# A change to a kernel

A Trainium2 kernel in raw Bass. Each change is traced through the code before it is run; then its result is given, and at the end why.

## The inputs

From the reference program:

~~~python
kernel_name = 'mk_decoder_postln_d1_seqx_r8_f72ed7'
~~~

The reference program's inputs, by name, type and shape:

~~~text
x: float32 [16, 64, 128]
ctx_1024: float32 [16, 64, 128]
L0_attn_W1: float32 [128, 384]
L0_attn_b1: float32 [384]
L0_attn_W2: float32 [128, 128]
L0_attn_b2: float32 [128]
L0_xattn_wq: float32 [128, 128]
L0_xattn_bq: float32 [128]
L0_xattn_wk: float32 [128, 128]
L0_xattn_bk: float32 [128]
L0_xattn_wv: float32 [128, 128]
L0_xattn_bv: float32 [128]
L0_xattn_wo: float32 [128, 128]
L0_xattn_bo: float32 [128]
L0_ffn_norm1_w: float32 [128]
L0_ffn_Wq: float32 [128, 128]
L0_ffn_Wk: float32 [128, 32]
L0_ffn_Wv: float32 [128, 32]
L0_ffn_Wo: float32 [128, 128]
L0_ffn_norm2_w: float32 [128]
L0_ffn_router_w: float32 [128, 8]
L0_ffn_router_b: float32 [8]
L0_ffn_W1: float32 [8, 128, 512]
L0_ffn_b1: float32 [8, 512]
L0_ffn_W2: float32 [8, 128, 512]
L0_ffn_b2: float32 [8, 512]
L0_ffn_W3: float32 [8, 512, 128]
L0_ffn_b3: float32 [8, 128]
~~~

## The kernel

This version passes the check below. Parts that the changes do not touch are left out, as marked.

~~~python
from contextlib import ExitStack
import numpy as np
import concourse.bass as bass
from concourse import mybir
F32 = mybir.dt.float32
BF16 = mybir.dt.bfloat16
I32 = mybir.dt.int32
ALU = mybir.AluOpType
ACT = mybir.ActivationFunctionType
AX = mybir.AxisListType
P = 128
D = 128
S = 64
B = 16
NT = B * S // P
HD = 8
NP = 8
FF = 512
NE = 8
SCALE = float(HD) ** -0.5
STAGES = 3
STEPS = STAGES * NT
RT_EXP = 12
LN_EPS = 1e-5
RMS_EPS = 1e-6
NG = 26
NJ = 24
C_ID = 0
C_I2 = C_ID + P
C_MASK = C_I2 + S
C_COS = C_MASK + 512
C_SIN = C_COS + D
C_MA = C_SIN + D
C_M8 = C_MA + 2
C_IOTA = C_M8 + NP
C_TRI = C_IOTA + P
C_J = C_TRI + P
C_K = C_J + NG
C_LT = C_K + NE
C_P = C_LT + NE * NE
C_T = C_P + 1
C_ORD = C_T + 2 * NT
C_END = C_ORD + NE
def decoder_kernel(nc, t_in, consts, out):
    ctx = ExitStack()
    with ctx:
        def sb(name, shape, dt=F32):
            return ctx.enter_context(nc.sbuf_tensor(name, shape, dt))
        def sem(name):
            return ctx.enter_context(nc.semaphore(name))
        bank = [ctx.enter_context(nc.psum_tensor(f"bank{i}", [P, 512], F32)) for i in range(8)]
        ps_score = [bank[0], bank[1]]
        ps_pt = [bank[2], bank[3]]
        ps_xt, ps_qkv, ps_o, ps_y = bank[4], bank[5], bank[6], bank[7]
        ps_v = ps_xt[:, 2 * P:3 * P]
        cst = sb("cst", [P, C_END])
        ident = cst[:, C_ID:C_ID + P]
# ... lines 58 to 62 left out
        ones_bf = sb("ones_bf", [3, P], BF16)
# ... lines 64 to 88 left out
        s_sb = sb("s_sb", [P, 2, 512])
        p_sb = sb("p_sb", [P, 2, 512])
        pt_sb = sb("pt_sb", [P, 2, 512])
# ... lines 92 to 99 left out
        half_neg = sb("half_neg", [P, 1])
        silu_first = sb("silu_first", [P, 1])
        all_in = sb("all_in", [P, 1])
        rope_a = sb("rope_a", [P, D])
        rope_b = sb("rope_b", [P, D])
        sq = sb("sq", [P, D])
        w1 = sb("w1", [P, NE, FF])
        w2 = sb("w2", [P, NE, FF])
        w3 = sb("w3", [P, NE, 4, D])
        rw = sb("rw", [P, NE])
        rb = sb("rb", [P, NE])
        b_raw = sb("b_raw", [NE, 2 * FF + D])
        b_hi = sb("b_hi", [NE, 2 * FF + D], BF16)
        b_mid = sb("b_mid", [NE, 2 * FF + D], BF16)
        b_lo = sb("b_lo", [NE, 2 * FF + D], BF16)
        b_row = sb("b_row", [3, NE, 2 * FF + D], BF16)
        xm = sb("xm", [P, NT, D])
        xmt = sb("xmt", [P, NT, D])
        logit = sb("logit", [P, NT, NE])
        rt = sb("rt", [P, 8, NT, NE])
        rv = sb("rv", [P, 8, NT])
        sel = sb("sel", [P, NT, NE], BF16)
        tri_bf = sb("tri_bf", [P, P], BF16)
        iota_bf = sb("iota_bf", [P, P], BF16)
        all1_bf = sb("all1_bf", [P, P], BF16)
        over = sb("over", [P, NE, NE])
        n_tiles = sb("n_tiles", [P, NE])
        first = sb("first", [P, NE])
        ex_f = sb("ex_f", [1, NJ, NE])
        ex_n = sb("ex_n", [1, NJ])
        quad_f = sb("quad_f", [1, 2, NJ // 2])
        quad_i = sb("quad_i", [1, NJ // 2], I32)
        last_i = sb("last_i", [1, 2], I32)
        dest = sb("dest", [P, NT, NE])
        slot_f = sb("slot_f", [P, 2, NT])
        slot_i = sb("slot_i", [P, 2, NT], I32)
        part_i = sb("part_i", [P, 2, 2 * NT], I32)
        part_f = sb("part_f", [P, 2, 2 * NT])
        lo_hot = sb("lo_hot", [P, 2 * NT, P], BF16)
        hi_hot = sb("hi_hot", [P, 2 * NT, NG])
        hi_p = sb("hi_p", [P, 2 * NT, NG], BF16)
        hi_t = sb("hi_t", [P, 2 * NT, NG], BF16)
        tok_i = sb("tok_i", [P, NG], I32)
        xs = sb("xs", [P, 2, P])
        xgt = sb("xgt", [P, 2, P])
        silu, hh, ht = s_sb, p_sb, pt_sb
        eo = sb("eo", [P, NJ, D])
        yg = k2[:, :, :, :, :].rearrange("q s b p k -> q (s b p k)")[:, 0:2 * NT * D].rearrange(
            "q (c e) -> q c e", e=D)
        acc = xr
        fstats = sb("fstats", [P, NT, 6])
        fmv = sb("fmv", [P, NT, 2])
# ... lines 152 to 160 left out
        in_w3rd = sem("in_w3rd")
        in_moe = sem("in_moe")
# ... lines 163 to 218 left out
        d_ex = sem("d_ex")
        d_xs = sem("d_xs")
# ... lines 221 to 227 left out
        g_yg = [sem(f"g_yg{t}") for t in range(NT)]
        pe_xgt = sem("pe_xgt")
        a_xgt = sem("a_xgt")
        pe_h = sem("pe_h")
        a_silu = sem("a_silu")
        d_hh = sem("d_hh")
        pe_ht = sem("pe_ht")
        a_ht = sem("a_ht")
        pe_e = sem("pe_e")
        d_eo = sem("d_eo")
        d_fin = sem("d_fin")
        xm_d = nc.dram_tensor("xm_scratch", (NT * P, D), F32, kind="Internal").ap()
        y_d = nc.dram_tensor("y_scratch", (NJ * P, D), F32, kind="Internal").ap()
        block = ctx.enter_context(nc.Block())
        def rstd_sum(n):
            return mv[:, n % 2, 0:1]
        def cnt_rs(n):
            return n + 1 if n < NT else (NT + 2 * (n - NT + 1) if n < 2 * NT else 3 * NT + (n - 2 * NT + 1))
        @block.sync
        def _(sp):
            tiles = "(t c) s e -> (c s) t e"
            sp.dma_start(x_tok[:, :, :], t_in["x"].rearrange(tiles, c=2)).then_inc(in_x, 16)
            sp.dma_start(w_raw[:, :], t_in["L0_attn_W1"]).then_inc(in_w, 16)
            sp.dma_start(w_o[:, 0, :], t_in["L0_attn_W2"]).then_inc(in_w, 16)
            b1 = t_in["L0_attn_b1"].rearrange("(h c d) -> c h d", c=3, d=HD)
            for c in range(3):
                sp.dma_start(bias_col[:, 0, c:c + 1], b1[c].rearrange("h (d u) -> h d u", u=1)).then_inc(in_b, 16)
            for c, n in enumerate(("bq", "bk", "bv")):
                sp.dma_start(bias_col[:, 1, c:c + 1],
                             t_in["L0_xattn_" + n].rearrange("(d u) -> d u", u=1)).then_inc(in_b, 16)
            for r, n in ((bias_row[:, 0, :], "L0_attn_b2"), (bias_row[:, 1, :], "L0_xattn_bo"),
                         (w_norm[:, 0, :], "L0_ffn_norm1_w"), (w_norm[:, 1, :], "L0_ffn_norm2_w")):
                sp.dma_start(r, t_in[n].rearrange("(a e) -> a e", a=1).to_broadcast([P, D])).then_inc(in_w3rd, 16)
            sp.dma_start(w_q[:, 2, :], t_in["L0_ffn_Wq"]).then_inc(in_w3rd, 16)
            sp.dma_start(w_o[:, 2, :], t_in["L0_ffn_Wo"]).then_inc(in_w3rd, 16)
            sp.dma_start(wkv_raw[:, 0, :], t_in["L0_ffn_Wk"]).then_inc(in_w3rd, 16)
            sp.dma_start(wkv_raw[:, 1, :], t_in["L0_ffn_Wv"]).then_inc(in_w3rd, 16)
            sp.dma_start(b_raw[:, 0:FF], t_in["L0_ffn_b1"]).then_inc(in_w3rd, 16)
            sp.dma_start(b_raw[:, FF:2 * FF], t_in["L0_ffn_b2"]).then_inc(in_w3rd, 16)
            sp.dma_start(b_raw[:, 2 * FF:], t_in["L0_ffn_b3"]).then_inc(in_w3rd, 16)
            sp.dma_start(c_tok[:, :, :], t_in["ctx_1024"].rearrange(tiles, c=2)).then_inc(in_ctx, 16)
            sp.dma_start(w1[:, :, :], t_in["L0_ffn_W1"].rearrange("e d f -> d e f")).then_inc(in_moe, 16)
            sp.dma_start(w2[:, :, :], t_in["L0_ffn_W2"].rearrange("e d f -> d e f")).then_inc(in_moe, 16)
            for e in range(NE):
                sp.dma_start(w3[:, e, :, :],
                             t_in["L0_ffn_W3"][e].rearrange("(c f) d -> f c d", f=P)).then_inc(in_moe, 16)
            sp.dma_start(rw[:, :], t_in["L0_ffn_router_w"]).then_inc(in_moe, 16)
            sp.dma_start(rb[:, :], t_in["L0_ffn_router_b"].rearrange("(a e) -> a e", a=1)
                         .to_broadcast([P, NE])).then_inc(in_moe, 16)
            sp.wait_ge(c_bparts, 5)
            for k, part in enumerate((b_hi, b_mid, b_lo)):
                sp.dma_start(b_row[k:k + 1, :, :], part[:, :]).then_inc(in_brow, 16)
            sp.wait_ge(c_zero, 7)
            sp.dma_start(y_d.rearrange("(a q) e -> q a e", q=P), eo[:, :, :]).then_inc(y_zero, 16)
            for t in range(NT):
                sp.wait_ge(d_xm, t + 1)
                sp.dma_start(xm_d[t * P:(t + 1) * P, :], xm[:, t, :]).then_inc(xm_out, 16)
            sp.wait_ge(y_zero, 16)
            sp.wait_ge(d_ex, 1)
            last = sp.value_load(last_i[0:1, 0:1], min_val=NT - 1, max_val=NJ // 2 - 1)
            with sp.Fori(0, last + 1) as i:
                sp.wait_ge(d_eo, 2 * i + 2)
                sp.dma_start(y_d.rearrange("(a q) e -> q a e", q=P)[:, bass.ds(i * 2, 2), :],
                             eo[:, bass.ds(i * 2, 2), :]).then_inc(y_out_s, 16)
            for t in range(NT):
                sp.wait_ge(d_fin, t + 1)
                sp.dma_start(out.rearrange(tiles, c=2)[:, t, :], y_out[:, t, :]).then_inc(out_done, 16)
            sp.wait_ge(out_done, 16 * NT)
        MOE_LOADS = 16 * (2 + NE + 2)
        @block.gpsimd
        def _(pool):
            g = nc.gpsimd
            g.memset(half_neg[:, :], -0.5).then_inc(c_half, 1)
            pool.wait_ge(in_cst, 16)
            pool.wait_ge(in_b, 96)
            pool.wait_ge(c_zero, 6)
            for s in range(3):
                for a in range(2):
                    g.tensor_tensor(bias_qa[:, s, a:a + 1], bias_col[:, s, 0:1], mask_a[:, a:a + 1],
                                    ALU.mult).then_inc(c_bqa, 1)
            def first_residual():
                pool.wait_ge(in_x, 16)
                pool.wait_ge(in_w3rd, 16 * 11)
                g.tensor_tensor(res_b[:, 0, :, :], x_tok[:, :, :],
                                bias_row[:, 0:1, :].to_broadcast([P, NT, D]), ALU.add).then_inc(c_resb, 1)
            def late_setup(i):
                if i < 2:
                    r, c = ((rope_c, C_COS), (rope_s, C_SIN))[i]
                    g.tensor_tensor(r[:, :], cst[:, c:c + D], w_norm[:, 0, :], ALU.mult).then_inc(c_rope, 1)
                elif i < 4:
                    g.tensor_copy((w_k, w_v)[i - 2][:, 2, :].rearrange("e (g r d) -> e g r d", r=4, d=HD),
                                  wkv_raw[:, i - 2, :].rearrange("e (g u d) -> e g u d", u=1, d=HD)
                                  .to_broadcast([P, 4, 4, HD])).then_inc(c_wkv, 1)
                else:
                    if i > 4:
                        pool.wait_ge(c_bparts, i - 4)
                    part = (b_hi, b_mid, b_lo)[(i - 4) // 2]
                    if i % 2 == 0:
                        g.tensor_copy(part[:, :], b_raw[:, :]).then_inc(c_bparts, 1)
                    else:
                        g.tensor_tensor(b_raw[:, :], b_raw[:, :], part[:, :], ALU.subtract).then_inc(c_bparts, 1)
            def expand_keys(n):
                pool.wait_ge(a_k, n + 1)
                if n >= 3:
                    pool.wait_ge(pe_s, 2 * (n - 2))
                g.tensor_tensor(
                    k2[:, n % 3, :, :, :],
                    kt[:, n % 2, :].rearrange("c (b u k) -> c b u k", b=2, u=1).to_broadcast([P, 2, NP, S]),
                    mask_p.rearrange("c (v p u) -> c v p u", v=1, u=1).to_broadcast([P, 2, NP, S]),
                    ALU.mult).then_inc(g_k2, 1)
            links = [0]
            def link():
                links[0] += 1
                pool.wait_ge(g_rq, links[0])
            def row_scale(n):
                s, i = n // NT, n % 2
                r = rstd[:, i, :]
                if s < 2:
                    pool.wait_ge(d_mv, n + 1)
                    if n >= 2:
                        pool.wait_ge(d_x, n - 1)
                        if n - 2 >= NT:
                            pool.wait_ge(d_ra, 2 * (n - 2 - NT + 1))
                    g.tensor_scalar(r[:, 0:1], mv[:, i, 1:2], LN_EPS, None, ALU.add).then_inc(g_rq, 1)
                    link()
                    g.tensor_tensor(r[:, 1:2], r[:, 0:1], half_neg[:, :], ALU.pow).then_inc(g_rs, 1)
                    if s == 1:
                        pool.wait_ge(g_rs, cnt_rs(n) - 1)
                        g.tensor_tensor(r[:, 2:3], r[:, 1:2], r[:, 1:2], ALU.mult).then_inc(g_rq, 1)
                        link()
                        g.tensor_tensor(r[:, 2:3], r[:, 2:3], mv[:, i, 1:2], ALU.mult).then_inc(g_rq, 1)
                        link()
                        g.tensor_scalar(r[:, 2:3], r[:, 2:3], RMS_EPS, None, ALU.add).then_inc(g_rq, 1)
                        link()
                        g.tensor_tensor(r[:, 3:4], r[:, 2:3], half_neg[:, :], ALU.pow).then_inc(g_rs, 1)
# ... lines 363 to 370 left out
            def add_bias(n):
                if n < NT:
                    pool.wait_ge(d_x, n + 1)
                    g.tensor_tensor(res_b[:, 1, n, :], x1[:, n, :], bias_row[:, 1, :], ALU.add).then_inc(c_resb, 1)
            def last_scale(a, b):
                pool.wait_ge(d_fmv, b)
                g.tensor_scalar(frstd[:, a:b, 0], fmv[:, a:b, 1], LN_EPS, None, ALU.add).then_inc(g_feps, 1)
                pool.wait_ge(g_feps, 1 if a == 0 else 2)
                g.tensor_tensor(frstd[:, a:b, 1], frstd[:, a:b, 0], half_neg[:, :].to_broadcast([P, b - a]),
                                ALU.pow).then_inc(g_frs, 1)
# ... lines 381 to 414 left out
        def _(pe):
            mm = nc.tensor.matmul
            def turn(o, i, idn):
                return mm(o, i, idn, start=True, stop=True, is_transpose=True)
# ... lines 419 to 452 left out
            def scores(n, b):
                m, i = 2 * n + b, n % 3
                if b == 0:
                    pe.wait_ge(a_q, 2 * (n + 1))
                    pe.wait_ge(g_k2, n + 1)
                if m >= 2:
                    pe.wait_ge(d_s, m - 1)
                mm(ps_score[b][:, :], ident_bf[:, :], mask_bf[:, :], start=True, stop=False)
                mm(ps_score[b][:, :], q2[:, i, b, :, :].rearrange("c a q -> c (a q)"),
                   k2[:, i, b, :, :].rearrange("c p k -> c (p k)"), start=False, stop=True).then_inc(pe_s, 1)
            def turn_p(n, b):
                m = 2 * n + b
                pe.wait_ge(a_p, m + 1)
                if m >= 2:
                    pe.wait_ge(a_pt, m - 1)
                for j in range(4):
                    k = turn(ps_pt[b][:, j * P:(j + 1) * P], p_sb[:, b, j * P:(j + 1) * P], ident)
                k.then_inc(pe_pt, 1)
            def values(n, b):
                m, i = 2 * n + b, n % 4
                pe.wait_ge(a_pt, m + 1)
                if b == 0:
                    pe.wait_ge(d_v, 4 * (n + 1))
                    if n >= 1:
                        pe.wait_ge(d_o, 2 * n)
                for j in range(4):
                    c = b * 136 + j * 34
                    k = mm(ps_o[:, c:c + 34], pt_sb[:, b, j * P:(j + 1) * P],
                           vbd[:, i, b, j, :, :].rearrange("k p c -> k (p c)"), start=True, stop=True)
                k.then_inc(pe_o, 1)
            def turn_o(n):
                i = n % 2
                pe.wait_ge(d_o, 2 * (n + 1))
                if n >= 1:
                    pe.wait_ge(d_res, n)
                for b in range(2):
                    k = mm(ps_y[:, b * S:(b + 1) * S], o_sb[:, i, b, :, :, :].rearrange("q p a d -> q (p a d)"),
                           fold2, start=True, stop=True)
                k.then_inc(pe_ot, 1)
            def out_proj(n):
                s, i = n // NT, n % 2
                pe.wait_ge(a_ot, n + 1)
                mm(ps_y[:, P:2 * P], ot_sb[:, i, :], w_o[:, s, :], start=True, stop=True).then_inc(pe_y, 1)
            def route_turn(h):
                for t in range(4 * h, 4 * h + 4):
                    pe.wait_ge(d_xm, t + 1)
                    k = turn(ps_pt[h][:, (t % 4) * P:(t % 4 + 1) * P], xm[:, t, :], ident)
                k.then_inc(pe_rt_turn, 1)
            def route_logits(h):
                pe.wait_ge(a_rt_copy, h + 1)
                pe.wait_ge(in_moe, MOE_LOADS)
                for t in range(4 * h, 4 * h + 4):
                    k = mm(ps_qkv[:, t * NE:(t + 1) * NE], xmt[:, t, :], rw[:, :], start=True, stop=True)
                k.then_inc(pe_lg, 1)
# ... lines 507 to 534 left out
                    out_proj(it - 2)
                if it == STEPS:
                    route_turn(0)
            route_turn(1)
            route_logits(0)
            route_logits(1)
            ps_rank, ps_count, ps_tok = bank[6][:, 0:NT * NE], bank[6][:, NT * NE:NT * NE + NE], bank[7][:, 0:NG]
            pe.wait_ge(d_sel, 1)
            pe.wait_ge(c_hot, 3)
            mm(ps_rank, tri_bf[:, :], sel[:, :, :].rearrange("q t e -> q (t e)"), start=True, stop=False)
            for t in range(NT - 1):
                u = NT - 1 - t
                mm(bank[6][:, (t + 1) * NE:NT * NE], all1_bf[:, :],
# ... lines 548 to 552 left out
            for c in range(2 * NT):
                pe.wait_ge(d_hot, 3 + c)
                mm(ps_tok, lo_hot[:, c, :], hi_p[:, c, :], start=(c == 0), stop=False)
                k = mm(ps_tok, lo_hot[:, c, :], hi_t[:, c, :], start=False, stop=(c == 2 * NT - 1))
            k.then_inc(pe_tok, 1)
            ps_h1, ps_h2 = [bank[0], bank[2]], [bank[1], bank[3]]
            ps_ht, ps_e, ps_xgt = bank[4], [bank[5], bank[6]], bank[7]
            def turn_slots():
                for u in range(2):
                    k = turn(ps_xgt[:, u * P:(u + 1) * P], xs[:, u, :], ident)
                k.then_inc(pe_xgt, 1)
            def up(u, e):
                for dst, w, c in ((ps_h1, w1, 0), (ps_h2, w2, FF)):
                    mm(dst[u][:, :], xgt[:, u, :], w[:, bass.ds(e, 1), :].rearrange("d a f -> d (a f)"),
                       start=True, stop=False)
                    mm(dst[u][:, :], ones_bf[:, :],
                       b_row[:, bass.ds(e, 1), c:c + FF].rearrange("d a f -> d (a f)"),
                       start=False, stop=True).then_inc(pe_h, 1)
            def turn_h(u):
                for c in range(4):
                    k = turn(ps_ht[:, c * P:(c + 1) * P], hh[:, u, c * P:(c + 1) * P], ident)
                k.then_inc(pe_ht, 1)
            def down(u, e):
                dst = ps_e[u][:, 0:D]
                for c in range(4):
                    mm(dst, ht[:, u, c * P:(c + 1) * P], w3[:, bass.ds(e, 1), c, :].rearrange("d a f -> d (a f)"),
                       start=(c == 0), stop=False)
                mm(dst, ones_bf[:, :], b_row[:, bass.ds(e, 1), 2 * FF:2 * FF + D].rearrange("d a f -> d (a f)"),
                   start=False, stop=True).then_inc(pe_e, 1)
            def experts_of(i):
                w = pe.value_load(quad_i[0:1, bass.ds(i, 1)], min_val=0, max_val=NE ** 4 - 1)
                return tuple(pe.snap((w >> 3 * k) & 7) for k in range(4))
            pe.wait_ge(in_brow, 48)
            pe.wait_ge(in_moe, MOE_LOADS)
            pe.wait_ge(d_ex, 1)
            pe.wait_ge(d_tok, 1)
            ea, eb, _, _ = experts_of(0)
            last = pe.value_load(last_i[0:1, 0:1], min_val=NT - 1, max_val=NJ // 2 - 1)
            pe.wait_ge(d_xs, 1)
            turn_slots()
            pe.wait_ge(a_xgt, 2)
            up(0, ea)
            pe.wait_ge(d_xs, 2)
            turn_slots()
            up(1, eb)
            pe.wait_ge(d_hh, 1)
            turn_h(0)
            with pe.Fori(0, last) as i:
                before_a, before_b, ea, eb = experts_of(i)
                pe.wait_ge(a_xgt, 2 * i + 3)
                up(0, ea)
                pe.wait_ge(d_hh, 2 * i + 2)
                pe.wait_ge(a_ht, 2 * i + 1)
                turn_h(1)
                pe.wait_ge(d_xs, i + 3)
                pe.wait_ge(a_xgt, 2 * i + 4)
                turn_slots()
                down(0, before_a)
                up(1, eb)
                pe.wait_ge(a_ht, 2 * i + 2)
                down(1, before_b)
                pe.wait_ge(d_hh, 2 * i + 3)
                turn_h(0)
            _, _, ea, eb = experts_of(last - 1)
            pe.wait_ge(d_hh, 2 * last + 2)
            pe.wait_ge(a_ht, 2 * last + 1)
            turn_h(1)
            down(0, ea)
            pe.wait_ge(a_ht, 2 * last + 2)
            down(1, eb)
        @block.scalar
        def _(act):
            A = nc.scalar.activation
            act.dma_start(cst[:, :], consts).then_inc(in_cst, 16)
            for c, n in enumerate(("wq", "wk", "wv", "wo")):
                act.dma_start(wx_raw[:, c, :], t_in["L0_xattn_" + n]).then_inc(in_wx, 16)
            def copy_xt(n):
                act.wait_ge(pe_xt, n + 1)
                if n >= 2:
                    act.wait_ge(pe_qkv, n - 1)
                w = 2 if n // NT == 1 else 1
                A(xt[:, n % 2, 0:w, :].rearrange("c x t -> c (x t)"), ps_xt[:, 0:w * P], ACT.Copy).then_inc(a_xt, 1)
            def copy_qk(n):
                s, i = n // NT, n % 2
# ... lines 637 to 641 left out
                if n >= 3:
                    act.wait_ge(pe_s, 2 * (n - 2))
                A(kt[:, i, :], ps_qkv[:, P:2 * P], ACT.Identity, bias=bias_col[:, s, 1:2]).then_inc(a_k, 1)
                for a in range(2):
                    A(q2[:, n % 3, :, a, :], ps_qkv[:, 0:P].rearrange("c (b q) -> c b q", b=2), ACT.Identity,
                      bias=bias_qa[:, s, a:a + 1], scale=mask_a[:, a:a + 1]).then_inc(a_q, 1)
            def exponent(n, b):
                m = 2 * n + b
                act.wait_ge(d_s, m + 1)
                if m >= 2:
                    act.wait_ge(pe_pt, m - 1)
                A(p_sb[:, b, :], s_sb[:, b, :], ACT.Exp, scale=SCALE).then_inc(a_p, 1)
            def copy_pt(n, b):
                m = 2 * n + b
                act.wait_ge(pe_pt, m + 1)
                if m >= 2:
                    act.wait_ge(pe_o, m - 1)
                A(pt_sb[:, b, :], ps_pt[b][:, :], ACT.Copy).then_inc(a_pt, 1)
            def copy_ot(n):
                s = n // NT
                act.wait_ge(pe_ot, n + 1)
                if n >= 2:
                    act.wait_ge(pe_y, n - 1)
                A(ot_sb[:, n % 2, :], ps_y[:, 0:P], ACT.Identity, bias=bias_col[:, s, 2:3]).then_inc(a_ot, 1)
            def square(n):
                t = n - 2 * NT
                act.wait_ge(d_res, n + 1)
                if t >= 1:
                    act.wait_ge(a_sq, t)
                if t >= 2:
                    act.wait_ge(g_rs, cnt_rs(n - 2))
                A(sq[:, :], h3[:, t, :], ACT.Square, accum_out=mv[:, n % 2, 0:1]).then_inc(a_sq, 1)
# ... lines 674 to 698 left out
            for h in range(2):
                act.wait_ge(pe_rt_turn, h + 1)
                A(xmt[:, 4 * h:4 * h + 4, :].rearrange("c t q -> c (t q)"), ps_pt[h][:, :], ACT.Copy).then_inc(a_rt_copy, 1)
            act.wait_ge(d_rt, RT_EXP)
            A(rv[:, 3, :], rv[:, 2, :], ACT.Exp).then_inc(a_rt, 1)
            act.wait_ge(c_half, 1)
            A(silu_first[:, :], half_neg[:, :], ACT.Silu)
            ps_h1 = [bank[0], bank[2]]
            def copy_slots(u):
                A(xgt[:, u, :], bank[7][:, u * P:(u + 1) * P], ACT.Copy).then_inc(a_xgt, 1)
            def gate(u):
                A(silu[:, u, :], ps_h1[u][:, :], ACT.Silu).then_inc(a_silu, 1)
            def copy_ht(u):
                A(ht[:, u, :], bank[4][:, :], ACT.Copy).then_inc(a_ht, 1)
            act.wait_ge(pe_xgt, 1)
            copy_slots(0)
            copy_slots(1)
            act.wait_ge(pe_h, 1)
            gate(0)
            act.wait_ge(pe_xgt, 2)
            act.wait_ge(pe_h, 2)
            copy_slots(0)
            act.wait_ge(pe_h, 3)
            gate(1)
            act.wait_ge(pe_h, 4)
            copy_slots(1)
            act.wait_ge(pe_ht, 1)
            copy_ht(0)
            act.wait_ge(d_ex, 1)
            last = act.value_load(last_i[0:1, 0:1], min_val=NT - 1, max_val=NJ // 2 - 1)
            with act.Fori(0, last) as i:
                act.wait_ge(pe_h, 4 * i + 5)
                act.wait_ge(d_hh, 2 * i + 1)
                gate(0)
                act.wait_ge(pe_ht, 2 * i + 2)
                copy_ht(1)
                act.wait_ge(pe_xgt, i + 3)
                copy_slots(0)
                act.wait_ge(pe_h, 4 * i + 7)
                act.wait_ge(d_hh, 2 * i + 2)
                gate(1)
                act.wait_ge(pe_h, 4 * i + 8)
                copy_slots(1)
                act.wait_ge(pe_ht, 2 * i + 3)
                copy_ht(0)
            act.wait_ge(pe_ht, 2 * last + 2)
            copy_ht(1)
        @block.vector
        def _(dve):
            v = nc.vector
            def row_max(n, b):
                m = 2 * n + b
                dve.wait_ge(pe_s, m + 1)
                if m >= 2:
                    dve.wait_ge(d_s, m - 1)
                v.tensor_reduce(smax[:, b, :], ps_score[b][:, :].rearrange("q (p k) -> q p k", k=S),
                                AX.X, ALU.max).then_inc(d_mx, 1)
            def minus_max(n, b):
                m = 2 * n + b
                dve.wait_ge(d_mx, m + 1)
                if m >= 2:
                    dve.wait_ge(a_p, m - 1)
                v.tensor_tensor(s_sb[:, b, :].rearrange("q (p k) -> q p k", k=S),
                                ps_score[b][:, :].rearrange("q (p k) -> q p k", k=S),
                                smax[:, b, :].rearrange("q (p u) -> q p u", u=1).to_broadcast([P, NP, S]),
                                ALU.subtract).then_inc(d_s, 1)
            def copy_v(n):
                i = n % 4
                dve.wait_ge(pe_qkv, n + 1)
                if n == 0:
                    dve.wait_ge(c_zero, 6)
                if n >= 4:
                    dve.wait_ge(pe_o, 2 * (n - 3))
                for b in range(2):
                    for p2 in range(2):
                        v.tensor_copy(vbd[p2 * S:(p2 + 1) * S, i, b, :, p2, 0:16],
                                      ps_v[b * S:(b + 1) * S, :]
                                      .rearrange("k (j p c) -> k j p c", p=2, c=16)[:, :, p2, :]).then_inc(d_v, 1)
            def norm_o(n):
# ... lines 778 to 787 left out
                for a in range(2):
                    q = slice(a * S, (a + 1) * S)
                    v.tensor_tensor(o_sb[q, i, :, :, a, :], o[q, :, :, a * HD:(a + 1) * HD],
                                    rsum[q, i, :].rearrange("q (b p u) -> q b p u", b=2, u=1)
                                    .to_broadcast([S, 2, NP, HD]), ALU.mult).then_inc(d_o, 1)
            def add_res(n):
                s, t, i = n // NT, n % NT, n % 2
# ... lines 795 to 868 left out
            def link(ins):
                chain[0] += 1
                ins.then_inc(d_rt, 1)
                dve.wait_ge(d_rt, chain[0])
# ... lines 873 to 875 left out
            def bc(ap):
                return ap.rearrange("q (t u) -> q t u", u=1).to_broadcast(full)
            dve.wait_ge(in_moe, MOE_LOADS)
            v.tensor_tensor(lg, ps_qkv[:, 0:NT * NE].rearrange("q (t e) -> q t e", e=NE),
                            rb[:, :].rearrange("q (u e) -> q u e", u=1).to_broadcast(full),
                            ALU.add).then_inc(d_lg, 1)
            dve.wait_ge(d_lg, 1)
            order = cst[:, C_ORD:C_ORD + NE].rearrange("q (u e) -> q u e", u=1).to_broadcast(full)
            def pick(src, vmax, one_hot):
                link(v.tensor_reduce(vmax, src, AX.X, ALU.max))
                link(v.tensor_tensor(rt[:, 0, :, :], src, bc(vmax), ALU.is_equal))
                link(v.tensor_tensor(rt[:, 1, :, :], rt[:, 0, :, :], order, ALU.mult))
                link(v.tensor_reduce(rv[:, 7, :], rt[:, 1, :, :], AX.X, ALU.max))
                link(v.tensor_tensor(one_hot, rt[:, 1, :, :], bc(rv[:, 7, :]), ALU.is_equal))
# ... lines 890 to 893 left out
            assert chain[0] == RT_EXP, chain
            v.tensor_tensor(sel[:, :, :], rt[:, 2, :, :], rt[:, 4, :, :], ALU.add).then_inc(d_sel, 1)
            dve.wait_ge(pe_rank, 1)
            pairs8 = [P, NE, NE]
            def rows(c, n):
                return cst[:, c:c + n].rearrange("q (u e) -> q u e", u=1)
# ... lines 900 to 920 left out
            link(v.tensor_tensor(hi_hot[:, :, :], rows(C_J, NG).to_broadcast(hot),
                                 part_f[:, 1, :].rearrange("q (c u) -> q c u", u=1).to_broadcast(hot), ALU.is_equal))
            v.tensor_scalar(hi_p[:, :, :], hi_hot[:, :, :], cst[:, C_P:C_P + 1], None, ALU.mult).then_inc(d_hot, 1)
            v.tensor_tensor(hi_t[:, :, :], hi_hot[:, :, :],
                            cst[:, C_T:C_T + 2 * NT].rearrange("q (c u) -> q c u", u=1).to_broadcast(hot),
                            ALU.mult).then_inc(d_hot, 1)
            dve.wait_ge(c_hot, 3)
            for c in range(2 * NT):
                v.tensor_scalar(lo_hot[:, c, :], iota_bf[:, :], part_f[:, 0, c:c + 1], None,
                                ALU.is_equal).then_inc(d_hot, 1)
            dve.wait_ge(pe_tok, 1)
            v.tensor_copy(tok_i[:, :], bank[7][:, 0:NG]).then_inc(d_tok, 1)
            ex = [1, NJ, NE]
            link(v.tensor_tensor(ex_f[:, :, :], first[0:1, :].rearrange("q (u e) -> q u e", u=1).to_broadcast(ex),
                                 cst[0:1, C_J:C_J + NJ].rearrange("q (j u) -> q j u", u=1).to_broadcast(ex), ALU.is_le))
            link(v.tensor_reduce(ex_n[:, :], ex_f[:, :, :], AX.X, ALU.add))
            link(v.tensor_scalar(ex_n[:, :], ex_n[:, :], -1.0, None, ALU.add))
            ex_pair = ex_n[:, :].rearrange("o (i u) -> o i u", u=2)
            link(v.scalar_tensor_tensor(quad_f[:, 0, :], ex_pair[:, :, 1], float(NE), ex_pair[:, :, 0],
                                        ALU.mult, ALU.add))
            link(v.scalar_tensor_tensor(quad_f[:, 1, 0:NJ // 2 - 1], quad_f[:, 0, 1:NJ // 2], float(NE * NE),
                                        quad_f[:, 0, 0:NJ // 2 - 1], ALU.mult, ALU.add))
            link(v.tensor_copy(quad_i[:, 0:NJ // 2 - 1], quad_f[:, 1, 0:NJ // 2 - 1]))
            link(v.scalar_tensor_tensor(last_i[:, 1:2], first[0:1, NE - 1:NE], -1.0, n_tiles[0:1, NE - 1:NE],
                                        ALU.add, ALU.add))
            v.tensor_scalar(last_i[:, 0:1], last_i[:, 1:2], 1, None, ALU.logical_shift_right).then_inc(d_ex, 1)
            dve.wait_ge(a_rt, 1)
            link(v.tensor_scalar(rv[:, 4, :], rv[:, 3, :], 1.0, None, ALU.add))
            link(v.reciprocal(rv[:, 5, :], rv[:, 4, :]))
            link(v.tensor_tensor(rv[:, 6, :], rv[:, 3, :], rv[:, 5, :], ALU.mult))
            ps_h2, ps_e = [bank[1], bank[3]], [bank[5], bank[6]]
            def take_slots(j):
                v.tensor_scalar(xs[:, :, :], xg[:, bass.ds(j, 2), :], 0.0, None, ALU.add).then_inc(d_xs, 1)
            def hidden(u):
                v.tensor_tensor(hh[:, u, :], ps_h2[u][:, :], silu[:, u, :], ALU.mult).then_inc(d_hh, 1)
            def keep_out(u, j):
                v.tensor_scalar(eo[:, bass.ds(j, 1), :].rearrange("q a e -> q (a e)"), ps_e[u][:, 0:D],
                                0.0, None, ALU.add).then_inc(d_eo, 1)
            dve.wait_ge(g_gather, 32)
            take_slots(0)
            dve.wait_ge(g_gather, 64)
            dve.wait_ge(pe_xgt, 1)
            take_slots(2)
            for u in range(2):
                dve.wait_ge(a_silu, u + 1)
                dve.wait_ge(pe_h, 2 * u + 2)
                hidden(u)
            dve.wait_ge(y_zero, 16)
            dve.wait_ge(d_ex, 1)
            last = dve.value_load(last_i[0:1, 0:1], min_val=NT - 1, max_val=NJ // 2 - 1)
            with dve.Fori(0, last) as i:
                dve.wait_ge(g_gather, 32 * i + 96)
                dve.wait_ge(pe_xgt, i + 2)
                take_slots(2 * i + 4)
                dve.wait_ge(a_silu, 2 * i + 3)
                dve.wait_ge(pe_h, 4 * i + 6)
                dve.wait_ge(pe_ht, 2 * i + 1)
                hidden(0)
                dve.wait_ge(pe_e, 2 * i + 1)
                keep_out(0, 2 * i)
                dve.wait_ge(pe_e, 2 * i + 2)
                keep_out(1, 2 * i + 1)
                dve.wait_ge(a_silu, 2 * i + 4)
                dve.wait_ge(pe_h, 4 * i + 8)
                dve.wait_ge(pe_ht, 2 * i + 2)
                hidden(1)
            for u in range(2):
                dve.wait_ge(pe_e, 2 * last + 1 + u)
                keep_out(u, 2 * last + u)
            fin = [2 * NT]
            def step(ins):
                fin[0] += 1
                ins.then_inc(d_st, 1)
                dve.wait_ge(d_st, fin[0])
            def normalise(t):
                dve.wait_ge(g_frs, 1 if t < NT - 1 else 2)
                v.tensor_scalar(y_out[:, t, :], acc[:, t, :], fmv[:, t, 0:1], frstd[:, t, 1:2],
                                ALU.subtract, ALU.mult).then_inc(d_fin, 1)
            dve.wait_ge(c_base, NT)
            for t in range(NT):
# ... lines 1001 to 1036 left out
def kernel(**inputs):
# ... lines 1038 to 1040 left out
    arrays, t_in = {}, {}
    for name, a in inputs.items():
        a = np.ascontiguousarray(a)
        arrays["in_" + name] = a
        t_in[name] = nc.dram_tensor("in_" + name, a.shape, mybir.dt.from_np(a.dtype), kind="ExternalInput").ap()
    arrays["in_consts"] = _consts()
    consts = nc.dram_tensor("in_consts", (P, C_END), F32, kind="ExternalInput").ap()
    out = nc.dram_tensor("out", (B, S, D), F32, kind="ExternalOutput").ap()
# ... lines 1049 to 1052 left out
~~~

## The check

Each version is built for the chip and then run in the instruction-level simulator with its race detector on. The run must end, and the outputs must be finite and agree with the reference within bounds. A version can fail by a data race, a semaphore race, a deadlock, NaN or inf, wrong values, a read of memory that it has not written, or a refusal by the build. The simulator fills memory that was never written with NaN and refuses most reads of bytes that still belong to an earlier tile.

## Change 1, to the kernel above

~~~diff
--- before.py
+++ after.py
@@ -23,6 +23,7 @@
 RT_EXP = 12
 LN_EPS = 1e-5
 RMS_EPS = 1e-6
+UP = 2 * FF + 2 * 4
 NG = 26
 NJ = 24
 C_ID = 0
@@ -103,16 +104,17 @@
         rope_a = sb("rope_a", [P, D])
         rope_b = sb("rope_b", [P, D])
         sq = sb("sq", [P, D])
-        w1 = sb("w1", [P, NE, FF])
-        w2 = sb("w2", [P, NE, FF])
+        w_up = sb("w_up", [P, NE, UP])
+        w_now = sb("w_now", [P, 2, UP])
+        bt_raw = sb("bt_raw", [NE * 4, 2, P])
         w3 = sb("w3", [P, NE, 4, D])
         rw = sb("rw", [P, NE])
         rb = sb("rb", [P, NE])
-        b_raw = sb("b_raw", [NE, 2 * FF + D])
-        b_hi = sb("b_hi", [NE, 2 * FF + D], BF16)
-        b_mid = sb("b_mid", [NE, 2 * FF + D], BF16)
-        b_lo = sb("b_lo", [NE, 2 * FF + D], BF16)
-        b_row = sb("b_row", [3, NE, 2 * FF + D], BF16)
+        b_raw = sb("b_raw", [NE, D])
+        b_hi = sb("b_hi", [NE, D], BF16)
+        b_mid = sb("b_mid", [NE, D], BF16)
+        b_lo = sb("b_lo", [NE, D], BF16)
+        b_row = sb("b_row", [3, NE, D], BF16)
         xm = sb("xm", [P, NT, D])
         xmt = sb("xmt", [P, NT, D])
         logit = sb("logit", [P, NT, NE])
@@ -125,10 +127,11 @@
         over = sb("over", [P, NE, NE])
         n_tiles = sb("n_tiles", [P, NE])
         first = sb("first", [P, NE])
-        ex_f = sb("ex_f", [1, NJ, NE])
-        ex_n = sb("ex_n", [1, NJ])
-        quad_f = sb("quad_f", [1, 2, NJ // 2])
+        ex_f = sb("ex_f", [1, NG, NE])
+        ex_n = sb("ex_n", [1, NG])
+        quad_f = sb("quad_f", [1, 2, NG // 2])
         quad_i = sb("quad_i", [1, NJ // 2], I32)
+        pair_i = sb("pair_i", [1, NG // 2], I32)
         last_i = sb("last_i", [1, 2], I32)
         dest = sb("dest", [P, NT, NE])
         slot_f = sb("slot_f", [P, 2, NT])
@@ -142,7 +145,7 @@
         tok_i = sb("tok_i", [P, NG], I32)
         xs = sb("xs", [P, 2, P])
         xgt = sb("xgt", [P, 2, P])
-        silu, hh, ht = s_sb, p_sb, pt_sb
+        silu, ht = s_sb, pt_sb
         eo = sb("eo", [P, NJ, D])
         yg = k2[:, :, :, :, :].rearrange("q s b p k -> q (s b p k)")[:, 0:2 * NT * D].rearrange(
             "q (c e) -> q c e", e=D)
@@ -231,8 +234,9 @@
         pe_h = sem("pe_h")
         a_silu = sem("a_silu")
         d_hh = sem("d_hh")
-        pe_ht = sem("pe_ht")
-        a_ht = sem("a_ht")
+        pe_bt = sem("pe_bt")
+        a_bt = sem("a_bt")
+        d_w = sem("d_w")
         pe_e = sem("pe_e")
         d_eo = sem("d_eo")
         d_fin = sem("d_fin")
@@ -262,12 +266,12 @@
             sp.dma_start(w_o[:, 2, :], t_in["L0_ffn_Wo"]).then_inc(in_w3rd, 16)
             sp.dma_start(wkv_raw[:, 0, :], t_in["L0_ffn_Wk"]).then_inc(in_w3rd, 16)
             sp.dma_start(wkv_raw[:, 1, :], t_in["L0_ffn_Wv"]).then_inc(in_w3rd, 16)
-            sp.dma_start(b_raw[:, 0:FF], t_in["L0_ffn_b1"]).then_inc(in_w3rd, 16)
-            sp.dma_start(b_raw[:, FF:2 * FF], t_in["L0_ffn_b2"]).then_inc(in_w3rd, 16)
-            sp.dma_start(b_raw[:, 2 * FF:], t_in["L0_ffn_b3"]).then_inc(in_w3rd, 16)
+            sp.dma_start(b_raw[:, :], t_in["L0_ffn_b3"]).then_inc(in_w3rd, 16)
             sp.dma_start(c_tok[:, :, :], t_in["ctx_1024"].rearrange(tiles, c=2)).then_inc(in_ctx, 16)
-            sp.dma_start(w1[:, :, :], t_in["L0_ffn_W1"].rearrange("e d f -> d e f")).then_inc(in_moe, 16)
-            sp.dma_start(w2[:, :, :], t_in["L0_ffn_W2"].rearrange("e d f -> d e f")).then_inc(in_moe, 16)
+            sp.dma_start(w_up[:, :, 0:FF], t_in["L0_ffn_W1"].rearrange("e d f -> d e f")).then_inc(in_moe, 16)
+            sp.dma_start(w_up[:, :, FF:2 * FF], t_in["L0_ffn_W2"].rearrange("e d f -> d e f")).then_inc(in_moe, 16)
+            for k, n in enumerate(("b1", "b2")):
+                sp.dma_start(bt_raw[:, k, :], t_in["L0_ffn_" + n].rearrange("e (c f) -> (e c) f", f=P)).then_inc(in_moe, 16)
             for e in range(NE):
                 sp.dma_start(w3[:, e, :, :],
                              t_in["L0_ffn_W3"][e].rearrange("(c f) d -> f c d", f=P)).then_inc(in_moe, 16)
@@ -293,7 +297,7 @@
                 sp.wait_ge(d_fin, t + 1)
                 sp.dma_start(out.rearrange(tiles, c=2)[:, t, :], y_out[:, t, :]).then_inc(out_done, 16)
             sp.wait_ge(out_done, 16 * NT)
-        MOE_LOADS = 16 * (2 + NE + 2)
+        MOE_LOADS = 16 * (2 + 2 + NE + 2)
         @block.gpsimd
         def _(pool):
             g = nc.gpsimd
@@ -307,7 +311,7 @@
                                     ALU.mult).then_inc(c_bqa, 1)
             def first_residual():
                 pool.wait_ge(in_x, 16)
-                pool.wait_ge(in_w3rd, 16 * 11)
+                pool.wait_ge(in_w3rd, 16 * 9)
                 g.tensor_tensor(res_b[:, 0, :, :], x_tok[:, :, :],
                                 bias_row[:, 0:1, :].to_broadcast([P, NT, D]), ALU.add).then_inc(c_resb, 1)
             def late_setup(i):
@@ -538,6 +542,9 @@
             route_turn(1)
             route_logits(0)
             route_logits(1)
+            for k in range(2):
+                m = turn(ps_pt[0][:, k * 32:(k + 1) * 32], bt_raw[:, k, :], ident[0:NE * 4, 0:NE * 4])
+            m.then_inc(pe_bt, 1)
             ps_rank, ps_count, ps_tok = bank[6][:, 0:NT * NE], bank[6][:, NT * NE:NT * NE + NE], bank[7][:, 0:NG]
             pe.wait_ge(d_sel, 1)
             pe.wait_ge(c_hot, 3)
@@ -556,29 +563,26 @@
                 k = mm(ps_tok, lo_hot[:, c, :], hi_t[:, c, :], start=False, stop=(c == 2 * NT - 1))
             k.then_inc(pe_tok, 1)
             ps_h1, ps_h2 = [bank[0], bank[2]], [bank[1], bank[3]]
-            ps_ht, ps_e, ps_xgt = bank[4], [bank[5], bank[6]], bank[7]
+            ps_e, ps_xgt = [bank[5], bank[6]], bank[7]
             def turn_slots():
                 for u in range(2):
                     k = turn(ps_xgt[:, u * P:(u + 1) * P], xs[:, u, :], ident)
                 k.then_inc(pe_xgt, 1)
-            def up(u, e):
-                for dst, w, c in ((ps_h1, w1, 0), (ps_h2, w2, FF)):
-                    mm(dst[u][:, :], xgt[:, u, :], w[:, bass.ds(e, 1), :].rearrange("d a f -> d (a f)"),
-                       start=True, stop=False)
-                    mm(dst[u][:, :], ones_bf[:, :],
-                       b_row[:, bass.ds(e, 1), c:c + FF].rearrange("d a f -> d (a f)"),
-                       start=False, stop=True).then_inc(pe_h, 1)
-            def turn_h(u):
+            def up(u):
+                for dst, o in ((ps_h1, 0), (ps_h2, FF)):
+                    for c in range(4):
+                        k = mm(dst[u][:, c * P:(c + 1) * P], w_now[:, u, o + c * P:o + (c + 1) * P], xgt[:, u, :],
+                               start=True, stop=True)
+                    k.then_inc(pe_h, 1)
+            def down(u, e, done):
+                dst = ps_e[u][:, 0:D]
+                mm(dst, ones_bf[:, :], b_row[:, bass.ds(e, 1), :].rearrange("d a f -> d (a f)"),
+                   start=True, stop=False)
                 for c in range(4):
-                    k = turn(ps_ht[:, c * P:(c + 1) * P], hh[:, u, c * P:(c + 1) * P], ident)
-                k.then_inc(pe_ht, 1)
-            def down(u, e):
-                dst = ps_e[u][:, 0:D]
-                for c in range(4):
-                    mm(dst, ht[:, u, c * P:(c + 1) * P], w3[:, bass.ds(e, 1), c, :].rearrange("d a f -> d (a f)"),
-                       start=(c == 0), stop=False)
-                mm(dst, ones_bf[:, :], b_row[:, bass.ds(e, 1), 2 * FF:2 * FF + D].rearrange("d a f -> d (a f)"),
-                   start=False, stop=True).then_inc(pe_e, 1)
+                    pe.wait_ge(d_hh, done + c + 1)
+                    k = mm(dst, ht[:, u, c * P:(c + 1) * P], w3[:, bass.ds(e, 1), c, :].rearrange("d a f -> d (a f)"),
+                           start=False, stop=(c == 3))
+                k.then_inc(pe_e, 1)
             def experts_of(i):
                 w = pe.value_load(quad_i[0:1, bass.ds(i, 1)], min_val=0, max_val=NE ** 4 - 1)
                 return tuple(pe.snap((w >> 3 * k) & 7) for k in range(4))
@@ -586,40 +590,36 @@
             pe.wait_ge(in_moe, MOE_LOADS)
             pe.wait_ge(d_ex, 1)
             pe.wait_ge(d_tok, 1)
-            ea, eb, _, _ = experts_of(0)
+            ea, _, _, _ = experts_of(0)
             last = pe.value_load(last_i[0:1, 0:1], min_val=NT - 1, max_val=NJ // 2 - 1)
             pe.wait_ge(d_xs, 1)
             turn_slots()
+            pe.wait_ge(a_xgt, 1)
+            pe.wait_ge(d_w, 1)
+            up(0)
+            pe.wait_ge(d_xs, 2)
             pe.wait_ge(a_xgt, 2)
-            up(0, ea)
-            pe.wait_ge(d_xs, 2)
             turn_slots()
-            up(1, eb)
-            pe.wait_ge(d_hh, 1)
-            turn_h(0)
+            pe.wait_ge(d_w, 2)
+            up(1)
+            down(0, ea, 0)
             with pe.Fori(0, last) as i:
-                before_a, before_b, ea, eb = experts_of(i)
+                _, before_b, ea, _ = experts_of(i)
                 pe.wait_ge(a_xgt, 2 * i + 3)
-                up(0, ea)
-                pe.wait_ge(d_hh, 2 * i + 2)
-                pe.wait_ge(a_ht, 2 * i + 1)
-                turn_h(1)
+                pe.wait_ge(d_w, 2 * i + 3)
+                pe.wait_ge(d_hh, 8 * i + 4)
+                up(0)
+                down(1, before_b, 8 * i + 4)
                 pe.wait_ge(d_xs, i + 3)
                 pe.wait_ge(a_xgt, 2 * i + 4)
                 turn_slots()
-                down(0, before_a)
-                up(1, eb)
-                pe.wait_ge(a_ht, 2 * i + 2)
-                down(1, before_b)
-                pe.wait_ge(d_hh, 2 * i + 3)
-                turn_h(0)
-            _, _, ea, eb = experts_of(last - 1)
-            pe.wait_ge(d_hh, 2 * last + 2)
-            pe.wait_ge(a_ht, 2 * last + 1)
-            turn_h(1)
-            down(0, ea)
-            pe.wait_ge(a_ht, 2 * last + 2)
-            down(1, eb)
+                pe.wait_ge(d_w, 2 * i + 4)
+                up(1)
+                pe.wait_ge(d_eo, 2 * i + 1)
+                down(0, ea, 8 * i + 8)
+            _, _, _, eb = experts_of(last - 1)
+            pe.wait_ge(d_eo, 2 * last)
+            down(1, eb, 8 * last + 4)
         @block.scalar
         def _(act):
             A = nc.scalar.activation
@@ -703,13 +703,17 @@
             A(rv[:, 3, :], rv[:, 2, :], ACT.Exp).then_inc(a_rt, 1)
             act.wait_ge(c_half, 1)
             A(silu_first[:, :], half_neg[:, :], ACT.Silu)
+            act.wait_ge(pe_bt, 1)
+            A(w_up[:, :, 2 * FF:UP].rearrange("f e (k c) -> f k e c", k=2),
+              ps_pt[0][:, 0:2 * NE * 4].rearrange("f (k e c) -> f k e c", k=2, c=4), ACT.Copy).then_inc(a_bt, 1)
             ps_h1 = [bank[0], bank[2]]
             def copy_slots(u):
                 A(xgt[:, u, :], bank[7][:, u * P:(u + 1) * P], ACT.Copy).then_inc(a_xgt, 1)
             def gate(u):
-                A(silu[:, u, :], ps_h1[u][:, :], ACT.Silu).then_inc(a_silu, 1)
-            def copy_ht(u):
-                A(ht[:, u, :], bank[4][:, :], ACT.Copy).then_inc(a_ht, 1)
+                for c in range(4):
+                    k = A(silu[:, u, c * P:(c + 1) * P], ps_h1[u][:, c * P:(c + 1) * P], ACT.Silu,
+                          bias=w_now[:, u, 2 * FF + c:2 * FF + c + 1])
+                    k.then_inc(a_silu, 1)
             act.wait_ge(pe_xgt, 1)
             copy_slots(0)
             copy_slots(1)
@@ -722,27 +726,20 @@
             gate(1)
             act.wait_ge(pe_h, 4)
             copy_slots(1)
-            act.wait_ge(pe_ht, 1)
-            copy_ht(0)
             act.wait_ge(d_ex, 1)
             last = act.value_load(last_i[0:1, 0:1], min_val=NT - 1, max_val=NJ // 2 - 1)
             with act.Fori(0, last) as i:
                 act.wait_ge(pe_h, 4 * i + 5)
-                act.wait_ge(d_hh, 2 * i + 1)
+                act.wait_ge(d_hh, 8 * i + 4)
                 gate(0)
-                act.wait_ge(pe_ht, 2 * i + 2)
-                copy_ht(1)
                 act.wait_ge(pe_xgt, i + 3)
+                act.wait_ge(pe_h, 4 * i + 6)
                 copy_slots(0)
                 act.wait_ge(pe_h, 4 * i + 7)
-                act.wait_ge(d_hh, 2 * i + 2)
+                act.wait_ge(d_hh, 8 * i + 8)
                 gate(1)
                 act.wait_ge(pe_h, 4 * i + 8)
                 copy_slots(1)
-                act.wait_ge(pe_ht, 2 * i + 3)
-                copy_ht(0)
-            act.wait_ge(pe_ht, 2 * last + 2)
-            copy_ht(1)
         @block.vector
         def _(dve):
             v = nc.vector
@@ -930,14 +927,15 @@
                                 ALU.is_equal).then_inc(d_hot, 1)
             dve.wait_ge(pe_tok, 1)
             v.tensor_copy(tok_i[:, :], bank[7][:, 0:NG]).then_inc(d_tok, 1)
-            ex = [1, NJ, NE]
+            ex = [1, NG, NE]
             link(v.tensor_tensor(ex_f[:, :, :], first[0:1, :].rearrange("q (u e) -> q u e", u=1).to_broadcast(ex),
-                                 cst[0:1, C_J:C_J + NJ].rearrange("q (j u) -> q j u", u=1).to_broadcast(ex), ALU.is_le))
+                                 cst[0:1, C_J:C_J + NG].rearrange("q (j u) -> q j u", u=1).to_broadcast(ex), ALU.is_le))
             link(v.tensor_reduce(ex_n[:, :], ex_f[:, :, :], AX.X, ALU.add))
             link(v.tensor_scalar(ex_n[:, :], ex_n[:, :], -1.0, None, ALU.add))
             ex_pair = ex_n[:, :].rearrange("o (i u) -> o i u", u=2)
             link(v.scalar_tensor_tensor(quad_f[:, 0, :], ex_pair[:, :, 1], float(NE), ex_pair[:, :, 0],
                                         ALU.mult, ALU.add))
+            link(v.tensor_copy(pair_i[:, :], quad_f[:, 0, :]))
             link(v.scalar_tensor_tensor(quad_f[:, 1, 0:NJ // 2 - 1], quad_f[:, 0, 1:NJ // 2], float(NE * NE),
                                         quad_f[:, 0, 0:NJ // 2 - 1], ALU.mult, ALU.add))
             link(v.tensor_copy(quad_i[:, 0:NJ // 2 - 1], quad_f[:, 1, 0:NJ // 2 - 1]))
@@ -951,42 +949,64 @@
             ps_h2, ps_e = [bank[1], bank[3]], [bank[5], bank[6]]
             def take_slots(j):
                 v.tensor_scalar(xs[:, :, :], xg[:, bass.ds(j, 2), :], 0.0, None, ALU.add).then_inc(d_xs, 1)
-            def hidden(u):
-                v.tensor_tensor(hh[:, u, :], ps_h2[u][:, :], silu[:, u, :], ALU.mult).then_inc(d_hh, 1)
+            def load_up(u, e):
+                v.tensor_copy(w_now[:, u, :], w_up[:, bass.ds(e, 1), :].rearrange("d a f -> d (a f)")).then_inc(d_w, 1)
+            def pair_of(i):
+                w = dve.value_load(pair_i[0:1, bass.ds(i, 1)], min_val=0, max_val=NE ** 2 - 1)
+                return dve.snap(w & 7), dve.snap((w >> 3) & 7)
+            def hidden(u, done):
+                for c in range(4):
+                    dve.wait_ge(a_silu, done + c + 1)
+                    v.scalar_tensor_tensor(ht[:, u, c * P:(c + 1) * P], ps_h2[u][:, c * P:(c + 1) * P],
+                                           w_now[:, u, 2 * FF + 4 + c:2 * FF + 5 + c], silu[:, u, c * P:(c + 1) * P],
+                                           ALU.add, ALU.mult).then_inc(d_hh, 1)
             def keep_out(u, j):
                 v.tensor_scalar(eo[:, bass.ds(j, 1), :].rearrange("q a e -> q (a e)"), ps_e[u][:, 0:D],
                                 0.0, None, ALU.add).then_inc(d_eo, 1)
+            dve.wait_ge(in_moe, MOE_LOADS)
+            dve.wait_ge(a_bt, 1)
+            dve.wait_ge(d_ex, 1)
+            ea, eb = pair_of(0)
+            load_up(0, ea)
+            load_up(1, eb)
             dve.wait_ge(g_gather, 32)
             take_slots(0)
             dve.wait_ge(g_gather, 64)
             dve.wait_ge(pe_xgt, 1)
             take_slots(2)
-            for u in range(2):
-                dve.wait_ge(a_silu, u + 1)
-                dve.wait_ge(pe_h, 2 * u + 2)
-                hidden(u)
+            ea, eb = pair_of(1)
+            dve.wait_ge(pe_h, 2)
+            hidden(0, 0)
+            dve.wait_ge(d_hh, 4)
+            load_up(0, ea)
+            dve.wait_ge(pe_h, 4)
+            hidden(1, 4)
+            dve.wait_ge(d_hh, 8)
+            load_up(1, eb)
             dve.wait_ge(y_zero, 16)
-            dve.wait_ge(d_ex, 1)
             last = dve.value_load(last_i[0:1, 0:1], min_val=NT - 1, max_val=NJ // 2 - 1)
+            dve.wait_ge(pe_e, 1)
+            keep_out(0, 0)
             with dve.Fori(0, last) as i:
+                ea, eb = pair_of(i + 2)
                 dve.wait_ge(g_gather, 32 * i + 96)
                 dve.wait_ge(pe_xgt, i + 2)
                 take_slots(2 * i + 4)
-                dve.wait_ge(a_silu, 2 * i + 3)
                 dve.wait_ge(pe_h, 4 * i + 6)
-                dve.wait_ge(pe_ht, 2 * i + 1)
-                hidden(0)
                 dve.wait_ge(pe_e, 2 * i + 1)
-                keep_out(0, 2 * i)
+                hidden(0, 8 * i + 8)
+                dve.wait_ge(d_hh, 8 * i + 12)
+                load_up(0, ea)
                 dve.wait_ge(pe_e, 2 * i + 2)
                 keep_out(1, 2 * i + 1)
-                dve.wait_ge(a_silu, 2 * i + 4)
                 dve.wait_ge(pe_h, 4 * i + 8)
-                dve.wait_ge(pe_ht, 2 * i + 2)
-                hidden(1)
-            for u in range(2):
-                dve.wait_ge(pe_e, 2 * last + 1 + u)
-                keep_out(u, 2 * last + u)
+                hidden(1, 8 * i + 12)
+                dve.wait_ge(d_hh, 8 * i + 16)
+                load_up(1, eb)
+                dve.wait_ge(pe_e, 2 * i + 3)
+                keep_out(0, 2 * i + 2)
+            dve.wait_ge(pe_e, 2 * last + 2)
+            keep_out(1, 2 * last + 1)
             fin = [2 * NT]
             def step(ins):
                 fin[0] += 1
~~~

### Trace

1. Hunks in order.
   - UP = 1032.
   - w1 and w2 become w_up [P,8,1032]; w_now [P,2,1032] and bt_raw [32,2,128] are new; the b_* buffers shrink to D.
   - ex_f, ex_n and quad_f go to NG; pair_i [1,13] is new; hh is gone.
   - Semaphores pe_ht and a_ht are out; pe_bt, a_bt and d_w are in.
   - Loads change, and so do MOE_LOADS and the in_w3rd wait.
   - PE: bias transposes into bank 2, an up that yields [f, token], a down with the bias first, and a new loop.
   - ACT: a bias copy into w_up, a gate in 4 chunks, no copy_ht.
   - DVE: pair_i, load_up, a 4-chunk hidden into ht, keep_out moved in the order.

2. Space and load counts. b_row alone falls from 18432 to 2048 bytes per partition, while w_now adds 8256, bt_raw 1024 and w_up 256, so the total shrinks. In_moe receives W1, W2, b1, b2, eight W3, rw and rb: 14 loads, 224, equal to MOE_LOADS. In_w3rd receives 4+2+2+1 = 9, equal to `16 * 9`. Waits in the unseen part of project cannot be checked.

3. Do the bias columns land correctly? bt_raw row is e*4+c. The transpose of [32,128] with a 32x32 identity gives [128,32] at columns k*32. ACT reads "(k e c)" and writes "f e (k c)", so b1 chunk c sits at 2*FF+c and b2 at 2*FF+4+c. These match gate and hidden. Bank 2 was last read by the xmt copy; route_logits waited a_rt_copy and in_moe before these turns. Bank 2 is next written by up(1), after d_w 2, which DVE raises only after `dve.wait_ge(a_bt, 1)`. Closed.

4. The arithmetic of up and down. lhsT = w_now[d, f chunk] and rhs = xgt[d, token] give [f, token]. Each chunk is one start/stop matmul. A later start clears the bank's bits but not its data, as the Trainium skill's PSUM page says, and nothing accumulates here. The ht chunk [f, token] is then legal as lhsT against w3[f, d]. The bias matmul opens the bank 5 or 6 group and the others add. The hidden operands are one PSUM tensor, one SBUF tensor and a [P,1] SBUF scalar, all starting at partition 0, which is legal for VectorE.

5. Indices. quad_f has 13 pairs, and pair_i[i+2] with last at most 11 reaches 12, in range. The value is at most 7*8+7 = 63. quad_i[0:11] is written, and experts_of reaches 10. xg slices reach 2*10+4+2 = 26. pair_i is linked before d_ex, which DVE waits for.

6. w_now. DVE loads tiles 0, 1, 2, 3 (d_w 1..4), then in trip i tiles 2i+4 and 2i+5 (d_w 2i+5, 2i+6). PE trip i needs tile 2i+2 and waits 2i+3, then tile 2i+3 and waits 2i+4: right. Overwrite of slot 0 in trip i follows pe_h 4i+6, a_silu 8i+12 and d_hh 8i+12, so PE, ACT and DVE reads are over. Slot 1 follows pe_h 4i+8 and d_hh 8i+16. Does DVE read its own load stale as a scalar? hidden waits a_silu, which follows pe_h, which follows d_w, so the load is complete.

7. ht, silu and xgt. hidden(0) in trip i overwrites tile 2i's ht after pe_e 2i+1, which is down of tile 2i. hidden(1) follows the pe_e 2i+2 wait, down of tile 2i+1. gate(0) waits d_hh 8i+4 and gate(1) waits 8i+8, the last readers of silu. copy_slots(0) waits pe_h 4i+6, the end of up(0). turn_slots waits a_xgt 2i+4 and d_xs i+3. up(0) waits d_hh 8i+4 for banks 0 and 1; up(1) comes after down(1), which waited 8i+8. All hold.

8. Banks 5 and 6. d_eo values: keep_out(0,0) gives 1; trip i gives keep_out(1,2i+1) = 2i+2 and keep_out(0,2i+2) = 2i+3. down(0) in trip i waits `pe.wait_ge(d_eo, 2 * i + 1)`, the read of tile 2i from bank 5: ordered. down(1) in trip i writes bank 6 and needs keep_out(1,2i-1), d_eo 2i. After the loop there is `pe.wait_ge(d_eo, 2 * last)`. Which line does this inside the loop?

9. Trip i=1 by hand. The needed event is keep_out(1,1) of DVE trip 0, d_eo 2. PE's waits before the first bank 6 matmul are:
   - in trip 0, after up(1), d_eo 1 (before the DVE loop) and d_hh 9..12 (hidden(0) of trip 0);
   - in trip 1, a_xgt 5, d_w 5 and d_hh 12.

   DVE trip 0 runs take_slots, hidden(0) to d_hh 12, load_up(0) to d_w 5, then keep_out(1,1), then hidden(1) from d_hh 13. So d_w 5 and d_hh 12 both come before keep_out(1,1). a_xgt 5 is ACT's copy_slots(0) of trip 0, gated by pe_xgt 3 and pe_h 6, neither behind that read.

10. Does down's own wait cover it? `pe.wait_ge(d_hh, done + c + 1)` is 13 for i=1, which does follow keep_out(1,1). But the new down issues `mm(dst, ones_bf[:, :], ...start=True, stop=False)` before that wait. d_xs 4, also behind the read, is waited only after down(1). Thus PE's bias write of bank 6 [:, 0:128] and DVE's read of the same bytes are unordered. up(0) in between only makes time pass. A middle trip, i=4, is alike: needed d_eo 8, held d_eo 7, d_w 11, d_hh 36. Since last is at least 7, such trips always occur.

11. The rest for a hang. pe_e 1 comes before the DVE loop from down(0), which waits on hh 1..4; DVE trip i needs pe_h 4i+6 from PE's up(0), whose waits are met by trip i-1; SP's d_eo 2i+2 covers tiles 2i and 2i+1. The last down(1) waits 8*last+5..8, matching hidden(1) of trip last-1. No cycle is found.

12. Weighing. Layout, counts and indices hold. A dynamic tensor_copy in load_up is new, and no printed rule bars it. The one open access is the in-loop bias matmul into bank 6 against keep_out(1, 2i-1), with no semaphore between them from i=1 on. The forecast is that the race detector reports this PE write against the DVE read.

Verdict before the run: it fails with a data race (chance of passing: 7 in 100).

### Result

The version failed with a data race.

~~~text
PsumBankConflict: PSUM bank conflict (core 0): PE WRITE(bank6) and the earlier DVE READ(bank6) both use PSUM bank 6, partitions 0-31, and nothing orders them: the earlier instruction is DVE instruction #470 and engine PE is only synchronized with DVE instructions through #469.
Prior Instruction I-4103 : DVE TensorScalarPtr out=[dt.float32@eo_set:R[DVE_tmp_4101][[3072, 128], [1, 128]]] in=[dt.float32@bank6_set:[[512, 128], [1, 128]], 0] op0=AluOpType.add reverse0=False op1=AluOpType.bypass reverse1=False apply_transpose=False is_tensor_scalar_addr=False is_scalar_tensor_tensor=False is_tensor_tensor_scan=False negate_second_output=False  update:S[d_eo]++1
Current Instruction I-2076 :  PE Matmult out=[dt.float32@bank6_set:[[512, 128], [1, 128]]] in=[dt.bfloat16@b_row_set:R[PE_tmp_2074][[1024, 3], [1, 128]], dt.bfloat16@ones_bf_set:[[128, 3], [1, 128]]] start_tensor_calc=True stop_tensor_calc=False tile_size=(32, 128) tile_position=(0, 0) 
~~~

## Trying a fix

Step 10 found it: the `PE WRITE(bank6)` is `down`'s bias matmul (`ones_bf`, `b_row`), issued before its `d_hh` waits, and DVE #470 is `keep_out(1, 2i-1)`, one past the #469 PE knows. A `d_eo` wait of `2 * i` before the in-loop `down(1, ...)` supplies the order.

~~~diff
--- before.py
+++ after.py
@@ -610,4 +610,5 @@
                 pe.wait_ge(d_hh, 8 * i + 4)
                 up(0)
+                pe.wait_ge(d_eo, 2 * i)
                 down(1, before_b, 8 * i + 4)
                 pe.wait_ge(d_xs, i + 3)
~~~

`d_eo` reaches `2 * i` with `keep_out(1, 2i-1)` of DVE trip i-1, so the last bank 6 read is ordered before the bias write. Trip 0 waits for 0 and passes at once. No cycle arises: that `keep_out` needs `pe_e` 2i, from `down(1, ...)` of PE trip i-1. Banks 0 to 3, 5 and 7 have ordered readers. What remains is a hidden second fault in the new layout or in left-out lines. Chance of passing: 87 in 100.

The patched version passed the check.

The run confirms that the added wait closes the reported conflict and that the new layout has no other fault the check finds; the patched version was not run on a chip. It cures the fault and keeps the whole change. Only an overlap of the bias matmul with the read that it must follow is given up. Moving that matmul below the first `d_hh` wait inside `down` would also order it, untested.

## Why change 1 failed

The rule is that two engines on one PSUM bank and quadrant must be ordered; the message and the Trainium skill's PSUM page both state it. By that page, an overlap on a chip raises `PSUM_COLLISION`, and the colliding read mostly gets wrong data; the early write could also replace an unread result (not run).

Before the change, `pe.wait_ge(d_hh, 2 * i + 2)` preceded `down(1, before_b)`. That count came from DVE's `hidden(1)`, issued after the `keep_out`.

The trace in hindsight. The trace's forecast was right, and by the real cause. Step 10 decided it, by noticing that the bias matmul precedes the d_hh wait in `down`. The counts of step 9 at i=1, d_eo 1 against the needed 2, d_w 5 and d_hh 12, recount correctly, as do d_eo 7, d_w 11 and d_hh 36 at i=4. The doubts in step 2 about `project` and in step 12 about the dynamic `tensor_copy` are settled for the check, since the patched version passes with both unchanged.

To carry over. When a matmul that opens a PSUM group is moved ahead of the wait in its helper, recheck at every call that some earlier wait covers the other engine's last access, read or write, to that bank and quadrant. A count raised by the instruction just before that access does not cover it.
